# A change to a kernel

A Trainium2 kernel in raw Bass. Each change is traced through the code before it is run; then its result is given, and at the end why.

## The inputs

The reference program's inputs, by name, type and shape:

~~~text
L0_attn_hidden_states: float32 [4, 512, 256]
L0_attn_w_qkv: float32 [768, 256]
L0_attn_w_o: float32 [256, 256]
L0_ffn_Wg: float32 [256, 8]
L0_ffn_w1: float32 [8, 256, 1024]
L0_ffn_w2: float32 [8, 1024, 256]
~~~

## The kernel

This version passes the check below. Parts that the changes do not touch are left out, as marked.

~~~python
from contextlib import ExitStack
import concourse.bass as bass
from concourse import mybir
F32 = mybir.dt.float32
F32R = mybir.dt.float32r
BF16 = mybir.dt.bfloat16
I32 = mybir.dt.int32
ALU = mybir.AluOpType
ACT = mybir.ActivationFunctionType
AX_X = mybir.AxisListType.X
P = 128
BATCH, SEQ, D = 4, 512, 256
TOK = BATCH * SEQ
T = TOK // P
DK = D // P
FF = 1024
FT = FF // P
E, K = 8, 2
CAP = -(-5 * TOK * K // (4 * E))
ST = CAP // P
LC = E * ST
HALF = CAP // 2
EPS = 1e-5
FAR = 4096
NEG = -3.0e38
class Chain:
    def __init__(self, engine, semaphore):
        self.engine, self.semaphore, self.count = engine, semaphore, 0
    def __call__(self, *instructions):
        for instruction in instructions:
            self.count += 1
            instruction.then_inc(self.semaphore, 1)
        self.engine.wait_ge(self.semaphore, self.count)
class Constants:
    def __init__(self, nc, enter):
        def sb(name, shape, dtype=F32):
            return enter(nc.sbuf_tensor(name, shape, dtype))
        self.identity = sb("identity", [P, P])
        self.identity_bf = sb("identity_bf", [P, P], BF16)
        self.earlier = sb("earlier", [P, P], BF16)
        self.ones = sb("ones", [P, P], BF16)
        self.lane = sb("lane", [P, P])
        self.slot_tile = sb("slot_tile", [P, LC])
        self.rank = sb("rank", [P, E])
        self.first_tile = sb("first_tile", [P, E])
        self.token1 = sb("token1", [P, K, T])
        self.not_first = sb("not_first", [P, E, T])
        self.hide_later = sb("hide_later", [P, P], BF16)
        self.hide_later_t = sb("hide_later_t", [P, P], BF16)
        self.filled = enter(nc.semaphore("filled"))
        self.ready = enter(nc.semaphore("tables_ready"))
    def fill(self, pool):
        for table, value in ((self.identity, 0.0), (self.identity_bf, 0.0), (self.earlier, 1.0), (self.ones, 1.0),
                             (self.not_first, 1.0), (self.hide_later, 0.0), (self.hide_later_t, 0.0)):
            pool.memset(table[:], value).then_inc(self.filled, 1)
        small = dict(allow_small_or_imprecise_dtypes=True)
        pool.iota(self.lane[:], [[1, P]], base=0, channel_multiplier=0, **small).then_inc(self.filled, 1)
        pool.iota(self.slot_tile[:], [[1, LC]], base=0, channel_multiplier=0, **small).then_inc(self.filled, 1)
        pool.iota(self.rank[:], [[-1, E]], base=E, channel_multiplier=0, **small).then_inc(self.filled, 1)
        pool.iota(self.first_tile[:], [[ST, E]], base=0, channel_multiplier=0, **small).then_inc(self.filled, 1)
        pool.iota(self.token1[:], [[0, K], [P, T]], base=1, channel_multiplier=1, **small).then_inc(self.filled, 1)
        pool.wait_ge(self.filled, 12)
        for table in (self.identity, self.identity_bf):
            pool.affine_select(table[:], table[:], [[-1, P]], ALU.not_equal, 1.0, base=0,
                               channel_multiplier=1).then_inc(self.filled, 1)
        pool.affine_select(self.earlier[:], self.earlier[:], [[1, P]], ALU.is_gt, 0.0, base=0,
                           channel_multiplier=-1).then_inc(self.filled, 1)
        pool.affine_select(self.not_first[:], self.not_first[:], [[0, E], [1, T]], ALU.is_gt, 0.0, base=0,
                           channel_multiplier=0).then_inc(self.filled, 1)
        pool.affine_select(self.hide_later[:], self.hide_later[:], [[-1, P]], ALU.is_ge, NEG, base=0,
                           channel_multiplier=1).then_inc(self.filled, 1)
        pool.affine_select(self.hide_later_t[:], self.hide_later_t[:], [[1, P]], ALU.is_ge, NEG, base=0,
                           channel_multiplier=-1).then_inc(self.filled, 1)
        pool.wait_ge(self.filled, 18)
        pool.sem_inc(self.ready, 1)
class Norm:
    def __init__(self, nc, enter, enter_semaphore, tag, x, xn, stats):
        self.x, self.xn = x, xn
        self.rounds, self.roots = 0, 0
        self.stats = stats
        self.moments = enter(nc.sbuf_tensor(f"{tag}_moments", [P, T, 2], F32))
        self.variance = enter(nc.sbuf_tensor(f"{tag}_variance", [P, T], F32))
        self.root = enter(nc.sbuf_tensor(f"{tag}_root", [P, T], F32))
        self.inverse = enter(nc.sbuf_tensor(f"{tag}_inverse", [P, T], F32))
        self.scratch = enter(nc.sbuf_tensor(f"{tag}_scratch", [P, T], F32))
        self.has_variance = enter_semaphore(nc.semaphore(f"{tag}_has_variance"))
        self.has_root = enter_semaphore(nc.semaphore(f"{tag}_has_root"))
    def statistics(self, v, chain, loaded, first, count):
        v.wait_ge(loaded, 16)
        for t in range(first, first + count):
            last = v.bn_stats(self.stats[:, t, :], self.x[:, t, :])
        chain(last)
        self.variances(v, chain, first, count)
    def variances(self, v, chain, first, count):
        tiles = slice(first, first + count)
        for t in range(first, first + count):
            last = v.bn_aggr(self.moments[:, t, :], self.stats[:, t, :])
        chain(last)
        v.tensor_scalar_add(self.variance[:, tiles], self.moments[:, tiles, 1], EPS).then_inc(self.has_variance, 1)
    def inverses(self, v, chain, first, count):
        tiles = slice(first, first + count)
        self.rounds += 1
        v.wait_ge(self.has_root, self.rounds)
        inverse, scratch = self.inverse[:, tiles], self.scratch[:, tiles]
        chain(v.reciprocal(inverse, self.root[:, tiles]))
        chain(v.tensor_tensor(scratch, inverse, inverse, ALU.mult))
        chain(v.tensor_tensor(scratch, scratch, self.variance[:, tiles], ALU.mult))
        chain(v.tensor_scalar(scratch, scratch, -0.5, 1.5, ALU.mult, ALU.add))
        chain(v.tensor_tensor(inverse, inverse, scratch, ALU.mult))
    def rows(self, v, first, count, normed):
        for t in range(first, first + count):
            v.tensor_scalar(self.xn[:, t, :], self.x[:, t, :], self.moments[:, t, 0:1], self.inverse[:, t:t + 1],
                            ALU.subtract, ALU.mult).then_inc(normed, 1)
    def scalar(self, s, first, count):
        self.roots += 1
        s.wait_ge(self.has_variance, self.roots)
        s.activation(self.root[:, first:first + count], self.variance[:, first:first + count], ACT.Sqrt).then_inc(self.has_root, 1)
def row_tiles(rows, first, count):
    return rows[first * P:(first + count) * P, :].rearrange("(t p) c -> p t c", p=P)
def feed_forward(nc, const, tag, x, stats, x_rows, sum_rows, xn_rows, Wg, w1, w2, first_phase, rows_stored):
    with ExitStack() as stack:
        enter = stack.enter_context
        def sb(name, shape, dtype=F32, enter=enter):
            return enter(nc.sbuf_tensor(f"{tag}_{name}", shape, dtype))
        def sem(name):
            return enter(nc.semaphore(f"{tag}_{name}"))
# ... lines 127 to 142 left out
        PARTS = 8
        PART = K * T // PARTS
        with ExitStack() as early:
            def eb(name, shape, dtype=F32):
                return sb(name, shape, dtype, early.enter_context)
# ... lines 148 to 181 left out
        ps_h = enter(nc.psum_tensor(f"{tag}_ps_h", [P, 2, 2, 512], F32))
        ps_o = enter(nc.psum_tensor(f"{tag}_ps_o", [P, 2, 512], F32))
        ps_x = enter(nc.psum_tensor(f"{tag}_ps_x", [P, 2, 512], F32))
        XB = [(0, 2), (2, 2), (4, 1)]
        CHUNK = SEQ // P
# ... lines 187 to 205 left out
        def expert_loop(engine, pair):
            with engine.Fori(0, E // 2 - 1) as i:
                pair(i, False)
            pair(E // 2 - 1, True)
# ... lines 210 to 216 left out
            def load_expert(e):
                sp.dma_start(w1_raw[:], w1[e].rearrange("(k p) f -> p k f", p=P)).then_inc(raw_loaded, 16)
                sp.dma_start(w2_raw[:], w2[e].rearrange("(f p) c -> p f c", p=P)).then_inc(raw_loaded, 16)
# ... lines 220 to 231 left out
        def _(pool):
# ... lines 233 to 250 left out
            def gather(e, par):
                pool.tensor_copy(gather_now[par][:], gather_index[:, bass.ds(e * ST, ST)]).then_inc(staged, 1)
                pool.wait_ge(staged, e + 1)
                pool.sem_inc(turn, 1)
                for b, (s0, n) in enumerate(XB):
                    for s in range(s0, s0 + n):
                        pool.indirect_dma_start(xg[par][:, s, :], None, xn_rows,
                                                bass.IndirectOffsetOnAxis(ap=gather_now[par][:, s:s + 1], axis=0)
                                                ).then_inc(gathered[par][b], 16)
            def add_out(e, par):
                for s in range(ST):
                    if s > 0:
                        pool.wait_ge(added, 16 * (ST * e + s))
                        pool.sem_inc(turn, 1)
                    pool.wait_ge(o_scaled, ST * e + s + 3)
                    pool.sem_inc(turn, 1)
                    pool.indirect_dma_start(sum_rows, bass.IndirectOffsetOnAxis(ap=add_now[par][:, s:s + 1], axis=0),
                                            scaled[par][:, s, :], None, bounds_check=last_row, oob_is_err=False,
                                            compute_op=ALU.add).then_inc(added, 16)
            def expert(e, par, last, first=False):
                if not last:
                    pool.wait_ge(x_turned, len(XB) * (e + 1))
# ... lines 273 to 294 left out
        def _(act):
            def split_w1(e, par):
                act.wait_ge(raw_loaded, 32 * (e + 1))
                act.activation(w1_hi[par][:], w1_raw[:], ACT.Copy).then_inc(w_hi_done, 1)
            def split_w2(e, par):
                act.activation(w2_hi[par][:], w2_raw[:], ACT.Copy).then_inc(w_hi_done, 1)
            norm.scalar(act, 0, CHUNK if first_phase else T)
            for n in range(DK * BATCH):
# ... lines 303 to 309 left out
                act.wait_ge(xn_turned, n + 1)
                act.activation(xn_t[:, k, g * SEQ:(g + 1) * SEQ], ps_h[:, n // 2 % 2, n % 2, :], ACT.Copy).then_inc(xn_t_ready, 1)
            act.wait_ge(logits_t_made, 1)
            act.activation(logits_t[:], ps_o[:, 0, :], ACT.Copy).then_inc(logits_t_kept, 1)
            act.wait_ge(exp_asked, 1)
            act.activation(exp_out[:], exp_in[:], ACT.Exp).then_inc(exp_done, 1)
            def split_x(e, par, b):
                s, n = XB[b]
                act.wait_ge(x_turned, len(XB) * e + b + 1)
                act.activation(xt_hi[:, :, s * P:(s + n) * P],
                               ps_x[:, (par + b) % 2, :].rearrange("p (k c) -> p k c", k=DK)[:, :, 0:n * P],
                               ACT.Copy).then_inc(x_hi_done, 1)
            def scale(e, par, s):
                act.wait_ge(o_made, ST * e + s + 1)
                act.activation(scaled[par][:, s, :], ps_o[:, (par + s) % 2, 0:D], ACT.Copy,
                               scale=gate_now[par][:, s:s + 1]).then_inc(o_scaled, 1)
# ... lines 326 to 345 left out
            def pair(i, last):
                expert(2 * i, 0, False)
                expert(2 * i + 1, 1, last)
            expert_loop(act, pair)
        @block.vector
        def _(v):
            chain = Chain(v, chained)
            def split_w1(e, par):
                v.wait_ge(w_hi_done, 2 * e + 1)
                v.tensor_tensor(w1_lo[par][:], w1_raw[:], w1_hi[par][:].bitcast(F32), ALU.subtract)
            def split_w2(e, par):
                v.wait_ge(w_hi_done, 2 * e + 2)
                v.tensor_tensor(w2_lo[par][:], w2_raw[:], w2_hi[par][:].bitcast(F32), ALU.subtract).then_inc(w_split, 1)
            def statistics(c):
                norm.statistics(v, chain, x_loaded[c], c * CHUNK, CHUNK)
# ... lines 361 to 371 left out
            split_w1(0, 0)
            v.wait_ge(const.ready, 1)
            v.wait_ge(logits_made, 1)
            chain(v.tensor_copy(logits[:].rearrange("p (g j) e -> p g j e", g=BATCH),
# ... lines 376 to 417 left out
            for h in range(PARTS):
# ... lines 419 to 421 left out
                v.tensor_tensor(of_tile[:, part], const.slot_tile[:].unsqueeze(1).broadcast_to(pairs),
                                column[:, part].unsqueeze(2).broadcast_to(pairs), ALU.is_equal).then_inc(tiles_ready, 1)
                v.wait_ge(tiles_ready, h + 1)
                v.tensor_tensor(by_pair[:, :, 1, :], of_tile[:, part],
                                gates[:].rearrange("p k t -> p (k t)")[:, part].unsqueeze(2).broadcast_to(pairs), ALU.mult)
                lanes = [P, PART, P]
                if h < PARTS - 1:
                    v.tensor_tensor(of_lane[:, part], const.lane[:].unsqueeze(1).broadcast_to(lanes),
                                    in_tile[:, part].unsqueeze(2).broadcast_to(lanes), ALU.is_equal).then_inc(lane_ready, PART)
                else:
                    for n in range(first, first + PART):
                        v.tensor_scalar(of_lane[:, n, :], const.lane[:], in_tile[:, n:n + 1], None, ALU.is_equal).then_inc(lane_ready, 1)
            by_slot = of_tile[:, 0, :]
            v.wait_ge(list_made, 1)
# ... lines 436 to 440 left out
            def split_x(e, par, b):
                s, n = XB[b]
                v.wait_ge(x_hi_done, len(XB) * e + b + 1)
                v.tensor_tensor(xt_lo[:, :, s * P:(s + n) * P],
                                ps_x[:, (par + b) % 2, :].rearrange("p (k c) -> p k c", k=DK)[:, :, 0:n * P],
                                xt_hi[:, :, s * P:(s + n) * P].bitcast(F32), ALU.subtract).then_inc(x_split, 1)
# ... lines 447 to 464 left out
            def pair(i, last):
                expert(2 * i, 0, False)
                expert(2 * i + 1, 1, last)
            expert_loop(v, pair)
        @block.tensor
        def _(pe):
            pe.wait_ge(const.ready, 1)
            def group_logits(g):
                if g == 0:
                    pe.wait_ge(wg_loaded, 16)
                pe.wait_ge(xn_t_ready, DK * (g + 1))
                for k in range(DK):
                    last = pe.matmul(ps_o[32 * g:32 * g + 32, 0, :], wg[:, k, :], xn_t[:, k, g * SEQ:(g + 1) * SEQ],
                                     start=(k == 0), stop=(k == DK - 1), skip_group_check=True)
                return last
# ... lines 480 to 498 left out
            pe.matmul(ps_x[:, 0, 0:E * T], const.ones[:], before_bf[:].rearrange("p e t -> p (e t)"),
                      start=False, stop=True).then_inc(positions_made, 1)
            pe.wait_ge(pads_clear, 1)
            for n in range(K * T):
# ... lines 503 to 508 left out
            def turn_x(i, par, batches):
                e = 2 * i + par
                for b in batches:
                    s0, n = XB[b]
                    pe.wait_ge(gathered[par][b], 16 * n * (i + 1))
                    pe.wait_ge(x_split, len(XB) * e + b + 1)
                    for k in range(DK):
                        for s in range(n):
                            at = k * 2 * P + s * P
                            last = pe.transpose(ps_x[:, (par + b) % 2, at:at + P],
                                                xg[par][:, s0 + s, k * P:(k + 1) * P], const.identity[:])
                    last.then_inc(x_turned, 1)
# ... lines 521 to 551 left out
            def pair(i, last):
                expert(i, 0, False)
                expert(i, 1, last)
            expert_loop(pe, pair)
def attention(nc, const, x, stats, x_rows, out_rows, w_qkv, w_o, rows_stored):
    HEADS, HD, STACK = 16, 16, 64
    UNIT_HEADS = HEADS // 2
    PAIRS = UNIT_HEADS // 2
    QT = SEQ // P
    GROUP = 4
    MAX_ROW = 3 * HD
    KEY_TILES = [(kt, min(kt * P, SEQ - 2 * P)) for kt in range(QT)]
    WIDTH = sum(SEQ - q0 for _, q0 in KEY_TILES)
    WIDE = (SEQ - KEY_TILES[0][1]) + (SEQ - KEY_TILES[1][1])
    SCORES = [(qt, (h, h + 1)) for qt in (0, 1) for h in range(0, UNIT_HEADS, 2)]
    SCORES += [(qt, (h,)) for qt in (2, 3) for h in range(UNIT_HEADS)]
    LEAD = [("project", 0), ("project", 1)]
    BESIDE = [[("turn", 0)], [("project", 2)], [("turn", 1)], [("project", 3), 0, 1], [("turn", 2), 2, 3], [4, 5],
              [("turn", 3), 6, 7], [8, 9], [10, 11, 12], [13, 14], [15, 16, 17], [18, 19], [20, 21], [22, 23], [], []]
    BESIDE = [[("scores", w) if isinstance(w, int) else w for w in beside] for beside in BESIDE]
    assert len(BESIDE) == 2 * UNIT_HEADS
    VALUES_AFTER = [8, 9, 10, 11]
    OUTPUTS_AFTER = 13
    MAXIMA_AFTER = 15
    PROJECT_AFTER = [2, 1, 3, 5]
    STATISTICS_AFTER = 15
    QKV, TURN, SCORED = {}, {}, {}
    USES = 0
# ... lines 580 to 582 left out
    BANKS = 3
    assert USES % BANKS == 0
    K_TURNS = [k + 1 for k in TURN.values()]
    BY_VECTOR = [k for k in range(USES) if k not in K_TURNS]
    KEPT = len(BY_VECTOR)
    NORM_AFTER = {1: 1, 4: 2, 9: 3}
    TURN_ROWS_AFTER = {5: 1, 10: 2, 16: 3}
    def kept_after(u, k):
        return KEPT * u + sum(j <= k for j in BY_VECTOR) + BANKS
    TAIL = ["outputs00", "maxima1", "outputs01", "heads0", "outputs10", "maxima0", "outputs11", "heads1", "out0", "out1"]
    def tail_number(b, use):
        at = TAIL.index(use)
        if b is LAST and at > TAIL.index("maxima0"):
            at -= 1
        return len(TAIL) * b + at + 1
    def maxima_number(b, hh):
        if hh == 1:
            return tail_number(b, "maxima1")
        return 0 if b is FIRST else tail_number(b - 1, "maxima0")
    FIRST, LAST = 0, BATCH - 1
    with ExitStack() as stack:
        enter = stack.enter_context
        def sb(name, shape, dtype=F32, enter=enter):
            return enter(nc.sbuf_tensor(f"at_{name}", shape, dtype))
        def sem(name):
            return enter(nc.semaphore(f"at_{name}"))
        w_hi = sb("w_hi", [P, 16, P], F32R)
        w_lo = sb("w_lo", [P, 16, P], F32R)
        xt = sb("xt", [P, 2, DK, SEQ], F32R)
        row_stack = [sb(f"row_stack{i}", [P, 2, UNIT_HEADS, STACK]) for i in range(2)]
        q_stack = [sb(f"q_stack{i}", [P, PAIRS, SEQ], F32R) for i in range(2)]
        k_stack = [sb(f"k_stack{i}", [P, 2, PAIRS, SEQ], F32R) for i in range(2)]
        v_ones = [sb(f"v_ones{i}", [P, QT, UNIT_HEADS, 32]) for i in range(2)]
        maxima = sb("maxima", [P, QT, 2, PAIRS])
        minus_max = sb("minus_max", [P, QT, 2, 2, PAIRS])
        max_t = sb("max_t", [4 * PAIRS, SEQ])
        xt_all = sb("xt_all", [P, 2, DK, TOK - SEQ], F32R)
        norm = Norm(nc, enter, enter, "at", x, x, stats)
        probs = [sb(f"probs{i}", [P, GROUP, WIDTH]) for i in range(2)]
        w_raw = probs[0][:].rearrange("p g c -> p (g c)")[:, 0:8 * D].rearrange("p (i c) -> p i c", c=D)
# ... lines 623 to 628 left out
        ps_keys = enter(nc.psum_tensor("at_ps_keys", [P, 3 * 512], F32))
        ps_pv = enter(nc.psum_tensor("at_ps_pv", [P, 512], F32))
        ps_4 = enter(nc.psum_tensor("at_ps_4", [P, 4, 512], F32))
        def front_bank(use):
            return ps_4[:, use % BANKS, :]
        tail_bank = ps_4[:, BANKS, :]
        def early_part(n, part):
            if n < 4:
                return (w_hi, w_lo)[part][:, 4 * n:4 * n + 4, :].rearrange("p a c -> p (a c)")
            g, k = (n - 4) // DK, n % DK
            return xt[:, part, k, :] if g == 0 else xt_all[:, part, k, (g - 1) * SEQ:g * SEQ]
        def early_bank(n):
            return ps_4[:, n, :] if n < 4 else ps_keys[:, (n - 4) % 3 * 512:((n - 4) % 3 + 1) * 512]
        def rows_turns(g):
            return range(4 + DK * g, 4 + DK * (g + 1))
        def keys_columns(half):
            return ps_keys[:, 0:WIDE] if half == 0 else ps_keys[:, 1024:1024 + WIDTH - WIDE]
        x_loaded = [sem(f"x_loaded{c}") for c in range(BATCH)]
# ... lines 647 to 649 left out
        filled, stacks_ready, v_ready, k_ready = sem("filled"), sem("stacks_ready"), sem("v_ready"), sem("k_ready")
# ... lines 651 to 653 left out
        v_kept, hi_done, stacked, k_turned = sem("v_kept"), sem("hi_done"), sem("stacked"), sem("k_turned")
# ... lines 655 to 661 left out
        def unit_loop(engine, front, step, finish):
            front(FIRST, 0)
            step(FIRST, 0, FIRST, 1, None)
            with engine.Fori(0, BATCH - 1) as b:
                step(b, 1, b + 1, 0, b)
                step(b + 1, 0, b + 1, 1, b)
            step(LAST, 1, None, None, LAST)
            finish(LAST)
        def front_alone(do, norm_rows, turn_rows):
            for i, (what, n) in enumerate(LEAD + sum(BESIDE, [])):
                do(what, n)
                if i in NORM_AFTER:
                    norm_rows(NORM_AFTER[i])
                if i in TURN_ROWS_AFTER:
                    turn_rows(TURN_ROWS_AFTER[i])
        @block.sync
        def _(sp):
            def load_rows(g):
                sp.dma_start(x[:, QT * g:QT * (g + 1), :], row_tiles(x_rows, QT * g, QT)).then_inc(x_loaded[g], 16)
# ... lines 681 to 685 left out
            def rows_of(table, b):
                return table[bass.ds(b * SEQ, SEQ), :].rearrange("(t p) c -> p t c", p=P)
            def load_xt(b):
                sp.wait_ge(front_made, USES * (2 * b - 1) + QKV[QT - 1] + 1)
                sp.dma_start(xt[:].rearrange("p a k c -> p (a k) c").bitcast(F32),
                             xt_all[:, :, :, bass.ds((b - 1) * SEQ, SEQ)].rearrange("p a k c -> p (a k) c").bitcast(F32)
                             ).then_inc(xt_loaded, 16)
            def insert_max(b, hh):
                sp.wait_ge(max_t_ready, 2 * b + hh + 1)
                for odd in range(2):
                    for c in range(2):
                        row = odd * STACK + MAX_ROW + c
                        sp.dma_start(q_stack[hh][row:row + 1, :, :].bitcast(F32),
                                     max_t[(2 * odd + c) * PAIRS:(2 * odd + c + 1) * PAIRS, :]).then_inc(max_in, 16)
            def store(b):
                sp.wait_ge(out_ready, b + 1)
                sp.dma_start(rows_of(out_rows, b), x[:, bass.ds(QT * b, QT), :]).then_inc(rows_stored, 16)
            def load_x(b):
                sp.dma_start(x_now[:], rows_of(x_rows, b)).then_inc(x_now_loaded, 16)
            def batch(b, next_xt):
                insert_max(b, 0)
                if next_xt:
                    load_xt(b + 1)
                store(b - 1)
                load_x(b)
                insert_max(b, 1)
# ... lines 712 to 722 left out
        def _(pool):
            for i in range(2):
                pool.memset(row_stack[i][:], 0.0).then_inc(filled, 1)
            for i in range(2):
                pool.memset(v_ones[i][:], 0.0).then_inc(filled, 1)
            pool.wait_ge(filled, 2)
            for i in range(2):
                pool.memset(row_stack[i][:, 1, :, MAX_ROW:MAX_ROW + 2], 1.0).then_inc(stacks_ready, 1)
            pool.wait_ge(filled, 4)
            for i in range(2):
                pool.memset(v_ones[i][:, :, :, HD:HD + 1], 1.0).then_inc(v_ready, 1)
            for i in range(2):
                pool.memset(k_stack[i][:].rearrange("p a b c -> p (a b c)").bitcast(F32), 0.0).then_inc(k_ready, 1)
            def front(b, hh):
                for t in range(QT):
                    stack_of = row_stack[t % 2]
                    pool.wait_ge(hi_done, QT * (2 * b + hh) + t + 1)
                    pool.sem_inc(turn_taken, 1)
                    pool.tensor_copy(stack_of[:, 0, :, HD:2 * HD], stack_of[:, 0, :, 0:HD])
                    pool.tensor_copy(stack_of[:, 1, :, 2 * HD:3 * HD], stack_of[:, 1, :, 0:HD]).then_inc(stacked, 1)
            def clear(b, hh, g, kt):
                heads = GROUP if g == 0 else GROUP - 1
                at = sum(SEQ - q0 for _, q0 in KEY_TILES[:kt]) + kt * P - KEY_TILES[kt][1]
                pool.wait_ge(exped, 2 * UNIT_HEADS * (2 * b + hh) + 2 * GROUP * g + 2 * (heads - 1) + kt // 2 + 3)
                pool.sem_inc(turn_taken, 1)
                pool.affine_select(probs[g][:, 0:heads, at:at + P], probs[g][:, 0:heads, at:at + P], [[0, heads], [1, P]],
                                   ALU.is_ge, 0.0, base=0, channel_multiplier=-1).then_inc(cleared, 1)
            def step(b, hh, next_b, next_hh, last_b):
                if next_b is not None:
                    front(next_b, next_hh)
                for g in range(2):
                    for kt in range(QT):
                        clear(b, hh, g, kt)
            unit_loop(pool, front, step, lambda b: None)
        @block.scalar
        def _(act):
            def early(n):
                act.wait_ge(early_made, n + 1)
                act.activation(early_part(n, 0), early_bank(n), ACT.Copy).then_inc(early_hi, 1)
            norm.scalar(act, 0, QT)
            for n in range(4):
# ... lines 764 to 768 left out
            act.wait_ge(v_ready, 2)
            act.wait_ge(k_ready, 2)
            def project(u, hh, t):
                act.wait_ge(front_made, USES * u + QKV[t] + 1)
                bank = front_bank(QKV[t])
                act.activation(row_stack[t % 2][:, :, :, 0:HD].rearrange("p a h c -> p (a h) c").bitcast(F32R),
                               bank[:, 0:2 * P].rearrange("p (h c) -> p h c", c=HD), ACT.Copy).then_inc(hi_done, 1)
                act.activation(v_ones[hh][:, t, :, 0:HD], bank[:, 2 * P:3 * P].rearrange("p (h c) -> p h c", c=HD),
                               ACT.Copy).then_inc(v_kept, 1)
            def turn(u, hh, t):
                at = slice(t * P, (t + 1) * P)
                act.wait_ge(front_made, USES * u + TURN[t] + 2)
                for odd in range(2):
                    rows = slice(odd * STACK, (odd + 1) * STACK)
                    last = act.activation(k_stack[hh][rows, odd, :, at],
                                          front_bank(TURN[t] + 1)[rows, :].rearrange("p (a c) -> p a c", c=P), ACT.Copy)
                last.then_inc(k_turned, 1)
            def do(u, hh, what, n):
                if what == "project":
                    project(u, hh, n)
                if what == "turn":
                    turn(u, hh, n)
            def exps(b, hh, i):
                h, half = i // 2, i % 2
                columns = slice(0, WIDE) if half == 0 else slice(WIDE, WIDTH)
                act.wait_ge(keys_made, 2 * UNIT_HEADS * (2 * b + hh) + i + 1)
                act.activation(probs[h // GROUP][:, h % GROUP, columns], keys_columns(half), ACT.Exp,
                               scale=float(HD) ** -0.5).then_inc(exped, 1)
            def keep_o_t(b, hh, g):
                act.wait_ge(pv_made, 2 * (2 * b + hh) + g + 1)
                act.activation(o_t[g][:], ps_pv[:], ACT.Copy).then_inc(o_t_kept, 1)
            def norm_rows(g):
                if g + 1 < BATCH:
                    norm.scalar(act, QT * (g + 1), QT)
            def front(b, hh):
                front_alone(lambda what, n: do(2 * b + hh, hh, what, n), norm_rows,
                            lambda g: [early(n) for n in rows_turns(g)])
            def keep_heads(b, k):
                act.wait_ge(tail_made, tail_number(b, f"heads{k}") + 1)
                act.activation(heads_t_hi[:, k, :], tail_bank, ACT.Copy).then_inc(heads_hi, 1)
            def step(b, hh, next_b, next_hh, last_b):
                def beside(work):
                    if next_b is not None:
                        for what, n in work:
                            do(2 * next_b + next_hh, next_hh, what, n)
# ... lines 814 to 823 left out
            def finish(b):
                keep_o_t(b, 1, 1)
                keep_heads(b, 1)
# ... lines 827 to 830 left out
        def _(v):
            chain = Chain(v, chained)
            def norm_rows(g):
                norm.inverses(v, chain, QT * g, QT)
                norm.rows(v, QT * g, QT, normed[g])
                if g + 1 < BATCH:
                    norm.statistics(v, chain, x_loaded[g + 1], QT * (g + 1), QT)
            def early(n):
                v.wait_ge(early_hi, n + 1)
                v.tensor_tensor(early_part(n, 1), early_bank(n), early_part(n, 0).bitcast(F32), ALU.subtract).then_inc(early_kept, 1)
# ... lines 841 to 848 left out
            def project(u, hh, t):
                bank = front_bank(QKV[t])
                stack_of = row_stack[t % 2]
                v.wait_ge(v_kept, QT * u + t + 1)
                v.tensor_tensor(stack_of[:, 0, :, 2 * HD:3 * HD], bank[:, 0:P].rearrange("p (h c) -> p h c", c=HD),
                                stack_of[:, 0, :, 0:HD], ALU.subtract)
                v.tensor_tensor(stack_of[:, 1, :, HD:2 * HD], bank[:, P:2 * P].rearrange("p (h c) -> p h c", c=HD),
                                stack_of[:, 1, :, 0:HD], ALU.subtract).then_inc(front_kept, 1)
            def turn(u, hh, t):
                v.wait_ge(front_made, USES * u + TURN[t] + 1)
                v.tensor_copy(q_stack[hh][:, :, t * P:(t + 1) * P],
                              front_bank(TURN[t]).rearrange("p (a c) -> p a c", c=P)).then_inc(front_kept, 1)
            def maximum(u, hh, n):
                qt, heads = SCORES[n]
                bank = front_bank(SCORED[n])
                v.wait_ge(front_made, USES * u + SCORED[n] + 1)
                if len(heads) == 2:
                    v.reduce_max(maxima[:, qt, :, heads[0] // 2],
                                 bank.rearrange("p (a c) -> p a c", a=2)[:, :, 0:(qt + 1) * P], AX_X).then_inc(front_kept, 1)
                else:
                    h = heads[0]
                    v.reduce_max(maxima[:, qt, h % 2, h // 2:h // 2 + 1], bank[:, 0:(qt + 1) * P], AX_X).then_inc(front_kept, 1)
            def negate(b, hh):
                u = 2 * b + hh
                most = maxima[:].rearrange("p q o a -> p (q o) a")
                hi = minus_max[:, :, :, 0, :].rearrange("p q o a -> p (q o) a")
                lo = minus_max[:, :, :, 1, :].rearrange("p q o a -> p (q o) a")
# ... lines 876 to 880 left out
                v.wait_ge(tail_made, maxima_number(b, hh) + 1)
                v.tensor_copy(max_t[:], tail_bank[0:4 * PAIRS, :]).then_inc(tail_kept, 1)
                v.wait_ge(tail_kept, maxima_number(b, hh) + 1)
                v.sem_inc(max_t_ready, 1)
            def do(u, hh, what, n):
                {"project": project, "turn": turn, "scores": maximum}[what](u, hh, n)
            def divide(b, hh, g):
                number = tail_number(b, f"outputs{hh}{g}")
                v.wait_ge(tail_made, number + 1)
                v.wait_ge(tail_kept, number)
                by_head = tail_bank.rearrange("p (q h c) -> p q h c", q=QT, h=GROUP)
                v.reciprocal(inverse[:], by_head[:, :, :, HD]).then_inc(inverse_done, 1)
                v.wait_ge(inverse_done, 2 * (2 * b + hh) + g + 1)
                columns = heads_out[:, :, (2 * hh + g) * GROUP * HD:(2 * hh + g + 1) * GROUP * HD]
                v.tensor_tensor(columns.rearrange("p q (h c) -> p q h c", h=GROUP), by_head[:, :, :, 0:HD],
                                inverse[:].unsqueeze(3).broadcast_to([P, QT, GROUP, HD]), ALU.mult).then_inc(tail_kept, 1)
            def front(b, hh):
                front_alone(lambda what, n: do(2 * b + hh, hh, what, n),
                            norm_rows,
                            lambda g: [early(n) for n in rows_turns(g)])
                negate(b, hh)
            def split_heads(b, k):
                v.wait_ge(heads_hi, DK * b + k + 1)
                v.tensor_tensor(heads_t_lo[:, k, :], tail_bank, heads_t_hi[:, k, :].bitcast(F32), ALU.subtract).then_inc(tail_kept, 1)
            def add_out(b, n):
                if n == 0:
                    v.wait_ge(x_now_loaded, 16 * (b + 1))
                v.wait_ge(tail_made, tail_number(b, f"out{n}") + 1)
                v.tensor_tensor(x[:, bass.ds(QT * b + 2 * n, 2), :].rearrange("p q c -> p (q c)"), tail_bank,
                                x_now[:, 2 * n:2 * n + 2, :].rearrange("p q c -> p (q c)"), ALU.add).then_inc(tail_kept, 1)
                if n == 1:
                    v.wait_ge(tail_kept, tail_number(b, "out1") + 1)
                    v.sem_inc(out_ready, 1)
            def statistics(b):
                for t in range(QT):
                    v.bn_stats(stats[:, bass.ds(QT * b + t, 1), :].rearrange("p o c -> p (o c)"),
                               x[:, bass.ds(QT * b + t, 1), :].rearrange("p o c -> p (o c)"))
            PROJECTION = [(split_heads, 0), (split_heads, 1), (add_out, 0), (add_out, 1)]
            def step(b, hh, next_b, next_hh, last_b):
                def beside(work):
                    if next_b is not None:
                        for what, n in work:
                            do(2 * next_b + next_hh, next_hh, what, n)
# ... lines 924 to 937 left out
            def finish(b):
                divide(b, 1, 1)
                for part, n in PROJECTION[1:]:
                    part(b, n)
                statistics(b)
            unit_loop(v, front, step, finish)
        @block.tensor
        def _(pe):
# ... lines 946 to 964 left out
            pe.wait_ge(early_kept, 6)
            def three(out, hi_hi, hi_lo, lo_hi, first=True, end=True):
                for n, (w, m) in enumerate((hi_hi, hi_lo, lo_hi)):
                    last = pe.matmul(out, w, m, start=(first and n == 0), stop=(end and n == 2))
                return last
            def use(u, k, kept=-1):
                before = k - BANKS
                if before in K_TURNS:
                    pe.wait_ge(k_turned, QT * u + K_TURNS.index(before) + 1)
                elif before >= 0:
                    kept = max(kept, before)
                elif kept < 0:
                    pe.wait_ge(front_kept, KEPT * u + k + 1)
                if kept >= 0:
                    pe.wait_ge(front_kept, kept_after(u, kept))
            def project(u, hh, t):
                use(u, QKV[t])
                out = front_bank(QKV[t])[:, 0:3 * P]
                at = slice(t * P, (t + 1) * P)
                for k in range(DK):
                    tiles = slice((2 * k + hh) * 3, (2 * k + hh + 1) * 3)
                    hi, lo = (w[:, tiles, :].rearrange("p a c -> p (a c)") for w in (w_hi, w_lo))
                    last = three(out, (xt[:, 0, k, at], hi), (xt[:, 0, k, at], lo), (xt[:, 1, k, at], hi),
                                 first=(k == 0), end=(k == DK - 1))
                last.then_inc(front_made, 1)
            def turn(u, hh, t):
                pe.wait_ge(stacked, QT * u + t + 1)
                for part in range(2):
                    use(u, TURN[t] + part, QKV[t] if part == 0 else -1)
                    for a in range(PAIRS):
                        last = pe.transpose(front_bank(TURN[t] + part)[:, a * P:(a + 1) * P],
                                            row_stack[t % 2][:, part, 2 * a:2 * a + 2, :].rearrange("p h c -> p (h c)"),
                                            const.identity[:])
                    last.then_inc(front_made, 1)
            def scores(u, hh, n):
                qt, heads = SCORES[n]
                tiles = max(2, qt + 1)
                if n == 0 or SCORES[n - 1][0] != qt:
                    pe.wait_ge(k_turned, QT * u + tiles)
                    use(u, SCORED[n], TURN[tiles - 1])
                else:
                    use(u, SCORED[n])
                keys = max(2 * P, (qt + 1) * P)
                for i, h in enumerate(heads):
                    out = front_bank(SCORED[n])[:, i * keys:(i + 1) * keys]
                    pe.matmul(out, q_stack[hh][:, h // 2, qt * P:(qt + 1) * P], k_stack[hh][:, h % 2, h // 2, 0:keys],
                              start=True, stop=False)
                    last = pe.matmul(out[:, qt * P:(qt + 1) * P], const.identity_bf[:], const.hide_later[:], start=False, stop=True)
                last.then_inc(front_made, 1)
            def turn_max(b, hh):
                pe.wait_ge(minus_ready, 2 * b + hh + 1)
                if b is not FIRST or hh > 0:
                    pe.wait_ge(tail_kept, maxima_number(b, hh))
                for qt in range(QT):
                    last = pe.transpose(tail_bank[0:4 * PAIRS, qt * P:(qt + 1) * P],
                                        minus_max[:, qt].rearrange("p o c a -> p (o c a)"), const.identity[:])
                last.then_inc(tail_made, 1)
            def do(u, hh, what, n):
                if what == "project" and n == 0 and hh == 0 and u is not FIRST:
                    pe.wait_ge(xt_loaded, 8 * u)
                {"project": project, "turn": turn, "scores": scores}[what](u, hh, n)
            def key_scores(b, hh, i):
                h, half = i // 2, i % 2
                q, k = q_stack[hh][:, h // 2, :], k_stack[hh][:, h % 2, h // 2, :]
                pe.wait_ge(exped, 2 * UNIT_HEADS * (2 * b + hh) + i + 1)
                for j, (kt, q0) in enumerate(KEY_TILES[2 * half:2 * half + 2]):
                    at = 512 * j if half == 0 else 1024 + 256 * j
                    out = ps_keys[:, at:at + SEQ - q0]
                    here = h == UNIT_HEADS - 1
                    last = pe.matmul(out, k[:, kt * P:(kt + 1) * P], q[:, q0:SEQ], start=True, stop=not here)
                    if here:
                        last = pe.matmul(out[:, kt * P - q0:(kt + 1) * P - q0], const.identity_bf[:], const.hide_later_t[:],
                                         start=False, stop=True)
                last.then_inc(keys_made, 1)
            def values(b, hh, g, kt):
                u = 2 * b + hh
                if kt == 0:
                    if g == 1:
                        pe.wait_ge(exped, 2 * UNIT_HEADS * (u + 1) + 2)
                    pe.wait_ge(o_t_kept, 2 * u + g + 1)
                pe.wait_ge(cleared, 2 * QT * u + QT * g + kt + 1)
                at = sum(SEQ - q0 for _, q0 in KEY_TILES[:kt])
                q0 = KEY_TILES[kt][1]
                for j in range(GROUP):
                    last = pe.matmul(ps_pv[32 * j:32 * j + 32, kt * P:SEQ], v_ones[hh][:, kt, g * GROUP + j, :],
                                     probs[g][:, j, at + kt * P - q0:at + SEQ - q0], start=(kt == 0), stop=(kt == QT - 1),
                                     skip_group_check=True)
                if kt == QT - 1:
                    last.then_inc(pv_made, 1)
            def all_values(b, hh):
                for kt in range(QT):
                    values(b, hh, 1, kt)
            def turn_o(b, hh, g):
                pe.wait_ge(o_t_kept, 2 * (2 * b + hh) + g + 2)
                pe.wait_ge(tail_kept, tail_number(b, f"outputs{hh}{g}"))
                for qt in range(QT):
                    last = pe.transpose(tail_bank[:, qt * P:(qt + 1) * P], o_t[g][:, qt * P:(qt + 1) * P], const.identity[:])
                last.then_inc(tail_made, 1)
            def turn_heads(b, k):
                pe.wait_ge(tail_kept, tail_number(b, f"heads{k}"))
                for qt in range(QT):
                    last = pe.transpose(tail_bank[:, qt * P:(qt + 1) * P], heads_out[:, qt, k * P:(k + 1) * P],
                                        const.identity[:])
                last.then_inc(tail_made, 1)
            def project_out(b, n):
                pe.wait_ge(tail_kept, tail_number(b, f"out{n}"))
                for i in range(2):
                    at = slice((2 * n + i) * P, (2 * n + i + 1) * P)
                    for k in range(DK):
                        hi, lo = (w[:, 12 + 2 * k:14 + 2 * k, :].rearrange("p a c -> p (a c)") for w in (w_hi, w_lo))
                        last = three(tail_bank[:, i * D:(i + 1) * D], (heads_t_hi[:, k, at], hi),
                                     (heads_t_hi[:, k, at], lo), (heads_t_lo[:, k, at], hi), first=(k == 0), end=(k == DK - 1))
                last.then_inc(tail_made, 1)
            PROJECTION = [(turn_heads, 0), (turn_heads, 1), (project_out, 0), (project_out, 1)]
            def front(b, hh):
                front_alone(lambda what, n: do(2 * b + hh, hh, what, n), lambda g: None,
                            lambda g: [early(n) for n in rows_turns(g)])
                pe.wait_ge(early_kept, 12)
            def step(b, hh, next_b, next_hh, last_b):
                def beside(work):
                    if next_b is not None:
                        for what, n in work:
                            do(2 * next_b + next_hh, next_hh, what, n)
# ... lines 1088 to 1105 left out
            def finish(b):
                all_values(b, 1)
                turn_o(b, 1, 1)
                for part, n in PROJECTION[1:]:
                    part(b, n)
            unit_loop(pe, front, step, finish)
def macaron_kernel(nc, hidden, w_qkv, w_o, Wg, w1, w2, out):
    x_rows = hidden.rearrange("b s c -> (b s) c")
    out_rows = out.rearrange("b s c -> (b s) c")
    after_first = nc.dram_tensor("after_first", (TOK, D), F32, kind="Internal").ap()
    normed_rows = nc.dram_tensor("normed_rows", (TOK, D), F32, kind="Internal").ap()
    with ExitStack() as stack:
        const = Constants(nc, stack.enter_context)
        x = stack.enter_context(nc.sbuf_tensor("x", [P, T, D], F32))
        stats = stack.enter_context(nc.sbuf_tensor("stats", [P, T, 6], F32))
        rows_stored = stack.enter_context(nc.semaphore("rows_stored"))
# ... lines 1122 to 1124 left out
_INS = ["L0_attn_hidden_states", "L0_attn_w_qkv", "L0_attn_w_o", "L0_ffn_Wg", "L0_ffn_w1", "L0_ffn_w2"]
_OUT = ((BATCH, SEQ, D), "float32")
def kernel(**inputs):
# ... lines 1128 to 1133 left out
    for name in _INS:
        a = _np.ascontiguousarray(inputs[name])
        arrays[f"in_{name}_dram"] = a
        args.append(nc.dram_tensor(f"in_{name}_dram", a.shape, _mybir.dt.from_np(a.dtype), kind="ExternalInput").ap())
    shape, dtype = _OUT
    args.append(nc.dram_tensor("out_0_dram", shape, _mybir.dt.from_np(_np.dtype(dtype)), kind="ExternalOutput").ap())
# ... lines 1140 to 1143 left out
~~~

## The check

Each version is built for the chip and then run in the instruction-level simulator with its race detector on. The run must end, and the outputs must be finite and agree with the reference within bounds. A version can fail by a data race, a semaphore race, a deadlock, NaN or inf, wrong values, a read of memory that it has not written, or a refusal by the build. The simulator fills memory that was never written with NaN and refuses most reads of bytes that still belong to an earlier tile.

## Change 1, to the kernel above

~~~diff
--- before.py
+++ after.py
@@ -45,13 +45,14 @@
         self.first_tile = sb("first_tile", [P, E])
         self.token1 = sb("token1", [P, K, T])
         self.not_first = sb("not_first", [P, E, T])
-        self.hide_later = sb("hide_later", [P, P], BF16)
-        self.hide_later_t = sb("hide_later_t", [P, P], BF16)
+        self.pick = sb("pick", [P, 2, P], BF16)
+        self.hide_half = sb("hide_half", [P, 2, P], BF16)
+        self.hide_half_t = sb("hide_half_t", [P, 2, P], BF16)
         self.filled = enter(nc.semaphore("filled"))
         self.ready = enter(nc.semaphore("tables_ready"))
     def fill(self, pool):
         for table, value in ((self.identity, 0.0), (self.identity_bf, 0.0), (self.earlier, 1.0), (self.ones, 1.0),
-                             (self.not_first, 1.0), (self.hide_later, 0.0), (self.hide_later_t, 0.0)):
+                             (self.not_first, 1.0), (self.pick, 0.0), (self.hide_half, 0.0), (self.hide_half_t, 0.0)):
             pool.memset(table[:], value).then_inc(self.filled, 1)
         small = dict(allow_small_or_imprecise_dtypes=True)
         pool.iota(self.lane[:], [[1, P]], base=0, channel_multiplier=0, **small).then_inc(self.filled, 1)
@@ -59,7 +60,7 @@
         pool.iota(self.rank[:], [[-1, E]], base=E, channel_multiplier=0, **small).then_inc(self.filled, 1)
         pool.iota(self.first_tile[:], [[ST, E]], base=0, channel_multiplier=0, **small).then_inc(self.filled, 1)
         pool.iota(self.token1[:], [[0, K], [P, T]], base=1, channel_multiplier=1, **small).then_inc(self.filled, 1)
-        pool.wait_ge(self.filled, 12)
+        pool.wait_ge(self.filled, 13)
         for table in (self.identity, self.identity_bf):
             pool.affine_select(table[:], table[:], [[-1, P]], ALU.not_equal, 1.0, base=0,
                                channel_multiplier=1).then_inc(self.filled, 1)
@@ -67,11 +68,19 @@
                            channel_multiplier=-1).then_inc(self.filled, 1)
         pool.affine_select(self.not_first[:], self.not_first[:], [[0, E], [1, T]], ALU.is_gt, 0.0, base=0,
                            channel_multiplier=0).then_inc(self.filled, 1)
-        pool.affine_select(self.hide_later[:], self.hide_later[:], [[-1, P]], ALU.is_ge, NEG, base=0,
-                           channel_multiplier=1).then_inc(self.filled, 1)
-        pool.affine_select(self.hide_later_t[:], self.hide_later_t[:], [[1, P]], ALU.is_ge, NEG, base=0,
-                           channel_multiplier=-1).then_inc(self.filled, 1)
-        pool.wait_ge(self.filled, 18)
+        HALF_ROWS = P // 2
+        for half in range(2):
+            rows = slice(half * HALF_ROWS, (half + 1) * HALF_ROWS)
+            pool.wait_ge(self.filled, 17 + 6 * half)
+            for part in range(2):
+                at = part * HALF_ROWS
+                pool.affine_select(self.pick[rows, part, :], self.pick[rows, part, :], [[-1, P]], ALU.not_equal, 1.0, base=at,
+                                   channel_multiplier=1).then_inc(self.filled, 1)
+                pool.affine_select(self.hide_half[rows, part, :], self.hide_half[rows, part, :], [[-1, P]], ALU.is_ge, NEG,
+                                   base=at, channel_multiplier=1).then_inc(self.filled, 1)
+                pool.affine_select(self.hide_half_t[rows, part, :], self.hide_half_t[rows, part, :], [[1, P]], ALU.is_ge, NEG,
+                                   base=-at, channel_multiplier=-1).then_inc(self.filled, 1)
+        pool.wait_ge(self.filled, 29)
         pool.sem_inc(self.ready, 1)
 class Norm:
     def __init__(self, nc, enter, enter_semaphore, tag, x, xn, stats):
@@ -563,7 +572,7 @@
     KEY_TILES = [(kt, min(kt * P, SEQ - 2 * P)) for kt in range(QT)]
     WIDTH = sum(SEQ - q0 for _, q0 in KEY_TILES)
     WIDE = (SEQ - KEY_TILES[0][1]) + (SEQ - KEY_TILES[1][1])
-    SCORES = [(qt, (h, h + 1)) for qt in (0, 1) for h in range(0, UNIT_HEADS, 2)]
+    SCORES = [(qt, (h, h + 2)) for qt in (0, 1) for h in (0, 1, 4, 5)]
     SCORES += [(qt, (h,)) for qt in (2, 3) for h in range(UNIT_HEADS)]
     LEAD = [("project", 0), ("project", 1)]
     BESIDE = [[("turn", 0)], [("project", 2)], [("turn", 1)], [("project", 3), 0, 1], [("turn", 2), 2, 3], [4, 5],
@@ -611,7 +620,7 @@
         xt = sb("xt", [P, 2, DK, SEQ], F32R)
         row_stack = [sb(f"row_stack{i}", [P, 2, UNIT_HEADS, STACK]) for i in range(2)]
         q_stack = [sb(f"q_stack{i}", [P, PAIRS, SEQ], F32R) for i in range(2)]
-        k_stack = [sb(f"k_stack{i}", [P, 2, PAIRS, SEQ], F32R) for i in range(2)]
+        k_stack = [sb(f"k_stack{i}", [P, PAIRS, SEQ], F32R) for i in range(2)]
         v_ones = [sb(f"v_ones{i}", [P, QT, UNIT_HEADS, 32]) for i in range(2)]
         maxima = sb("maxima", [P, QT, 2, PAIRS])
         minus_max = sb("minus_max", [P, QT, 2, 2, PAIRS])
@@ -732,7 +741,7 @@
             for i in range(2):
                 pool.memset(v_ones[i][:, :, :, HD:HD + 1], 1.0).then_inc(v_ready, 1)
             for i in range(2):
-                pool.memset(k_stack[i][:].rearrange("p a b c -> p (a b c)").bitcast(F32), 0.0).then_inc(k_ready, 1)
+                pool.memset(k_stack[i][:].rearrange("p a c -> p (a c)").bitcast(F32), 0.0).then_inc(k_ready, 1)
             def front(b, hh):
                 for t in range(QT):
                     stack_of = row_stack[t % 2]
@@ -778,11 +787,8 @@
             def turn(u, hh, t):
                 at = slice(t * P, (t + 1) * P)
                 act.wait_ge(front_made, USES * u + TURN[t] + 2)
-                for odd in range(2):
-                    rows = slice(odd * STACK, (odd + 1) * STACK)
-                    last = act.activation(k_stack[hh][rows, odd, :, at],
-                                          front_bank(TURN[t] + 1)[rows, :].rearrange("p (a c) -> p a c", c=P), ACT.Copy)
-                last.then_inc(k_turned, 1)
+                act.activation(k_stack[hh][:, :, at], front_bank(TURN[t] + 1).rearrange("p (a c) -> p a c", c=P),
+                               ACT.Copy).then_inc(k_turned, 1)
             def do(u, hh, what, n):
                 if what == "project":
                     project(u, hh, n)
@@ -863,7 +869,7 @@
                 bank = front_bank(SCORED[n])
                 v.wait_ge(front_made, USES * u + SCORED[n] + 1)
                 if len(heads) == 2:
-                    v.reduce_max(maxima[:, qt, :, heads[0] // 2],
+                    v.reduce_max(maxima[:, qt, heads[0] % 2, heads[0] // 2:heads[0] // 2 + 2],
                                  bank.rearrange("p (a c) -> p a c", a=2)[:, :, 0:(qt + 1) * P], AX_X).then_inc(front_kept, 1)
                 else:
                     h = heads[0]
@@ -1007,9 +1013,12 @@
                 keys = max(2 * P, (qt + 1) * P)
                 for i, h in enumerate(heads):
                     out = front_bank(SCORED[n])[:, i * keys:(i + 1) * keys]
-                    pe.matmul(out, q_stack[hh][:, h // 2, qt * P:(qt + 1) * P], k_stack[hh][:, h % 2, h // 2, 0:keys],
+                    rows = slice(h % 2 * STACK, (h % 2 + 1) * STACK)
+                    pe.matmul(out, q_stack[hh][rows, h // 2, qt * P:(qt + 1) * P], k_stack[hh][rows, h // 2, 0:keys],
                               start=True, stop=False)
-                    last = pe.matmul(out[:, qt * P:(qt + 1) * P], const.identity_bf[:], const.hide_later[:], start=False, stop=True)
+                    for part in range(2):
+                        last = pe.matmul(out[:, qt * P:(qt + 1) * P], const.pick[rows, part, :], const.hide_half[rows, part, :],
+                                         start=False, stop=(part == 1))
                 last.then_inc(front_made, 1)
             def turn_max(b, hh):
                 pe.wait_ge(minus_ready, 2 * b + hh + 1)
@@ -1025,7 +1034,8 @@
                 {"project": project, "turn": turn, "scores": scores}[what](u, hh, n)
             def key_scores(b, hh, i):
                 h, half = i // 2, i % 2
-                q, k = q_stack[hh][:, h // 2, :], k_stack[hh][:, h % 2, h // 2, :]
+                rows = slice(h % 2 * STACK, (h % 2 + 1) * STACK)
+                q, k = q_stack[hh][rows, h // 2, :], k_stack[hh][rows, h // 2, :]
                 pe.wait_ge(exped, 2 * UNIT_HEADS * (2 * b + hh) + i + 1)
                 for j, (kt, q0) in enumerate(KEY_TILES[2 * half:2 * half + 2]):
                     at = 512 * j if half == 0 else 1024 + 256 * j
@@ -1033,8 +1043,9 @@
                     here = h == UNIT_HEADS - 1
                     last = pe.matmul(out, k[:, kt * P:(kt + 1) * P], q[:, q0:SEQ], start=True, stop=not here)
                     if here:
-                        last = pe.matmul(out[:, kt * P - q0:(kt + 1) * P - q0], const.identity_bf[:], const.hide_later_t[:],
-                                         start=False, stop=True)
+                        for part in range(2):
+                            last = pe.matmul(out[:, kt * P - q0:(kt + 1) * P - q0], const.pick[rows, part, :],
+                                             const.hide_half_t[rows, part, :], start=False, stop=(part == 1))
                 last.then_inc(keys_made, 1)
             def values(b, hh, g, kt):
                 u = 2 * b + hh
~~~

### Trace

**Step 1, the hunks.**
- Constants: `hide_later`/`hide_later_t` go. `pick`, `hide_half` and `hide_half_t` come, each `[P, 2, P]` BF16.
- `fill`: eight memsets, first wait 13, a loop of twelve selects on partition halves with waits 17 and 23, last wait 29.
- `SCORES`: the pairs become `(h, h + 2)` for h in (0, 1, 4, 5).
- `k_stack` loses its parity dimension, and its memset follows.
- ACT `turn`: one copy of all 128 partitions, `k_turned` +1.
- `maximum`: output slice `[:, qt, h % 2, h//2 : h//2+2]`.
- PE `scores` and `key_scores`: operands on 64 partitions, the mask as two matmuls.

**Step 2, the counts of `filled`.** Memsets: identity, identity_bf, earlier, ones, not_first, pick, hide_half, hide_half_t = 8. Five iotas make 13, matching `wait_ge(self.filled, 13)`. The two identity selects, `earlier` and `not_first` bring 17. Half 0 waits 17 and adds 2 × 3 = 6, giving 23. Half 1 waits 17 + 6 = 23 and adds 6, giving 29. The last wait is 29, then `ready` rises. Each wait equals everything issued so far, so no partial set can meet it. All three new tables are fully memset before their in-place selects, and the twelve selects touch disjoint slices. The PE starts with `pe.wait_ge(const.ready, 1)`, so its reads follow every write.

**Step 3, the contents of the tables.** With the channel counted from the slice's first partition (c = 0..63), `pick` has value `at + c - j` and puts 1.0 where j = at + c. `hide_half` keeps 0 where at + c ≥ j and puts NEG where j is later. `hide_half_t` has value j − at − c and puts NEG where j is earlier. Contracting 64 rows gives out[m, j] += hide for row m: part 0 covers m = 0..63, part 1 covers m = 64..127. Each output row receives exactly one non-zero selector, so NEG is added once. −3.0e38 stays finite, and zero times it is a zero.

Does the channel restart at the slice's first partition for rows 64..127? If it were absolute, the odd half would select the wrong rows. The Trainium skill does not say how this select counts channels. The calls use the same `base=at` for both halves, which is right under counting from the operand's start. No printed line contradicts that, but no printed line proves it: this remains the main uncertainty about values.

**Step 4, the new `k_stack`.** The output of part 1 of PE `turn` in the bank has row = head-parity × 64 + feature and columns (a c) = 4 × 128. The transpose source `row_stack[..., 2 * a:2 * a + 2, :]` puts the even head in rows 0..63 and the odd head in 64..127. The ACT copy has source [128, 4, 128] and target `k_stack[hh][:, :, at]` [128, 4, 128]: shapes agree. `act.wait_ge(k_ready, 2)` still orders the memsets ahead of it. Earlier, the other parity's rows were zero, so the 128-row contraction equalled the 64-row one now taken. Is anything of a head outside its 64 rows? HD pieces use 0..47, `MAX_ROW` 48 and 49; `insert_max` writes `odd * STACK + MAX_ROW + c`, rows 48, 49, 112, 113. All of it lies inside `rows`, so nothing is lost.

**Step 5, order of reads and writes of `k_stack`.** `scores` waits `k_turned, QT * u + tiles`. For qt = 0, tiles = 2 and keys = 256: two turned tiles, written. For qt = 3, tiles = 4 and keys = 512: all written. Increment count per turn is still one, now on the only copy. For reuse, ACT writes unit u's stack after `front_made` of unit u, which a PE instruction behind the `key_scores` of unit u − 2 raises. Could a 64-row matmul finish after a later full-array one? The Trainium skill's TensorE page states that matmuls start and end in program order, across row tiles too. That closes the reuse.

**Step 6, pairs and maxima.** n = 0: heads (0, 2) write parity 0, slots 0:2. n = 1: (1, 3) write parity 1, slots 0:2. n = 2: (4, 6) write parity 0, slots 2:4. n = 3: (5, 7) write parity 1, slots 2:4. All eight entries are covered once; n = 4..7 repeat for qt = 1. The bank viewed `a=2` has head h in columns 0..255 and h + 2 in 256..511, in the order of the output slice. The length of `SCORES` stays 8 + 16 = 24, so `BESIDE` indices 0..23 and the qt order hold. `negate` is partly left out; the layout of `maxima` it reads has not changed.

**Step 7, row tiles in one bank.** The PSUM page of the Trainium skill warns that TensorE writes from different row tiles into one bank × quadrant collide. In `scores`, a pair such as (0, 2) uses rows 0..63 for both score matmuls and all four mask matmuls; (1, 3) uses 64..127. The old pairing (h, h + 1) would have mixed tiles here; the new one does not. The single heads in qt = 2, 3 alternate parity but move to another `front_bank`. For return to the same bank three uses later, `use` waits `kept_after(u, before)`, which needs the DVE maximum of the earlier contents. For k < 2 it waits `KEPT * u + k + 1`, and for k = 2 `kept_after(u, 0)`, covering the previous unit's last banks; those are score uses kept by DVE.

**Step 8, row tiles in `ps_keys`.** i = 0, 1 are head 0; i = 2, 3 are head 1, the other row tile. Half 0 writes columns 0..511 and 512..895, banks 0 and 1. Half 1 writes 1024..1279 and 1280..1535, both in bank 2, by one head. Does i = 2 meet i = 0 in bank 0? `exped` is offset by 2, as `clear`'s `+ 3` shows: for g = 0, kt = 0, heads = 4 it asks 9, the exps of i = 6. Thus i = 2 waits for 3, the exp of i = 0, which itself followed `keys_made`. For the last, i = 14, the wait is 15, the exp of i = 12. Across units, i = 0 waits 16u + 1, the preceding unit's i = 14 exp. Different tiles in a bank are therefore separated by semaphore. Early full-array writes there are closed by `pe.wait_ge(early_kept, 12)`.

**Step 9, masks and legality.** Only h = 7 is masked in `key_scores`, rows 64..127 for score and mask alike. The start/stop chain is True/False, False/False, False/True; the mask columns were written by the first matmul, so both parts add. In `scores`, the second head's `start=True` clears the bank's bits only after the first head's group is complete. Operands start at partition 0 or 64, both allowed, and both operands of each matmul start alike. The stationary side has 128 columns, the moving side at most 512. The maximum reads PSUM through one input only. Space falls: 16 KiB saved on `k_stack`, under 1.5 KiB added.

**Step 10, weighing.** No printed line shows a fault. The riskiest new access is alternating row tiles in shared PSUM banks, closed by the same-parity pairs together with `use` and `pe.wait_ge(exped, ...)`. Remaining doubt lies with channel counting in the half-partition selects, and with the parts of `step` that are left out. The forecast is that the version passes.

Verdict before the run: it passes the check (chance of passing: 87 in 100).

### Result

The version passed the check. It also gave the right result on a Trainium2 chip.

## Why change 1 passed

A near version failed with a data race:

~~~text
RaceCondition: Serialization hazard (Pool instruction with Q7 core 4 reading SBUF partitions 64-79 then Pool instruction with Q7 core 0 reading SBUF partitions 64-79): the earlier instruction is Pool instruction #23 and engine Pool is only synchronized with Pool instructions through #19 when the current instruction issues; two Q7 cores both reading, or both writing, the same 16 SBUF partitions at the same time can corrupt data and hang the Pool engine (seen on trn2 hardware). Make the Pool engine wait for the earlier instruction's completion before it issues the current one.
Earlier instruction:
[cut]
~~~

From that version to this one:

~~~diff
--- before.py
+++ after.py
@@ -72,4 +72,5 @@
         for half in range(2):
             rows = slice(half * HALF_ROWS, (half + 1) * HALF_ROWS)
+            pool.wait_ge(self.filled, 17 + 6 * half)
             for part in range(2):
                 at = part * HALF_ROWS
~~~

The fragile place is `fill`. The settled rule, matching the message, is that Pool counts its Q7 cores from the operand's start partition. Selects on all 128 partitions let core 4 serve 64-79, while the half 1 selects, whose `rows` are 64..127, give 64-79 to core 0. The GPSIMD page of the Trainium skill adds that consecutive Pool instructions are no barrier between cores.

The near version lacks only `pool.wait_ge(self.filled, 17 + 6 * half)`. Its message has core 4 reading 64-79 in #23, then core 0 reading 64-79, with Pool synchronized only through #19. The four instructions after #19 fit the four full-width selects (`identity`, `identity_bf`, `earlier`, `not_first`), so #23 is likely the `not_first` select and the reader likely the first half 1 select.

Here half 0 waits for 17 (8 memsets, 5 iotas, 4 selects) and half 1 for 23, so all full-width selects are complete. The half 0 selects keep the same core map on 0-63, so the wait for 17 already covers this pair; a version with that one alone was not run. `pool.wait_ge(self.filled, 29)` guards later full-width Pool work. The replaced `hide_later` selects were full-width, with one map throughout.

The trace in hindsight. Step 2 carried the decision: its counts 13, 17, 23 and 29 recount correctly and show that each wait covers everything issued. It judged them only by data and disjoint slices, though, and never met the shift of Q7 cores that makes the wait inside the loop necessary. Step 10 named the row tiles as riskiest; the near version's failure lay in `fill` instead. Steps 7 and 8 recount: same-parity pairs, and `exped` 3 for i = 2 and 15 for i = 14. Step 3 left open how a half-partition select counts channels; the correct result in the simulator and on the chip settles that for this case. Steps 6 and 10 noted left-out parts of `negate` and `step`.

To carry over. When Pool work on all partitions is followed by Pool work on a slice starting at another partition, recompute which Q7 core serves each 16 partitions, and check that a completion wait separates the two wherever the cores differ, even if the tables are disjoint.
